# A change to a kernel

A Trainium2 kernel in raw Bass. Each change is traced through the code before it is run; then its result is given, and at the end why.

## The kernel

This version passes the check below. Parts that the changes do not touch are left out, as marked.

~~~python
import concourse.bass as bass
from concourse import mybir
from contextlib import ExitStack
P = 128
B, N, D = 8, 512, 512
HKV, R, HD = 4, 4, 32
DFF = 2048
TT = N // P
KD = D // P
NJ = DFF // P
RING = 3
WEIGHTS_AHEAD = 2
NC = 4 * KD
SH1, SC1, SH2, SC2 = (i * KD for i in range(4))
EPS = 1e-5
# ... lines 16 to 23 stand in the diff
    (0, 1): ("", "", "VT", ""),
    (0, 2): ("T1", "T2", "", ""),
    (0, 3): ("", "T3", "Ka", ""),
    (1, 0): ("Kb", "", "Kc", "Kd O0abc"),
    (1, 1): ("O0d", "", "O1a", "O1b"),
    (1, 2): ("", "O1c", "O1d Q0ab", "Q0c"),
    (1, 3): ("Q0d", "", "O2a", ""),
    (2, 0): ("O2b", "O2c", "", "O2d"),
    (2, 1): ("", "", "O3a", "O3b"),
    (2, 2): ("O3c", "O3d Q1a", "", ""),
    (2, 3): ("", "Q1b", "Q1c", "Q1d"),
    (3, 0): ("", "Q2a", "Q2b", "Q2c"),
    (3, 1): ("", "", "Q2d", "Va"),
    (3, 2): ("", "Vb", "Vc", ""),
    (3, 3): ("", "Vd", "", ""),
}
LAST_FILL = {
# ... lines 41 to 43 left out
    (0, 3): ("", "", "T0", ""),
# ... lines 45 to 79 left out
def parts_of(token):
# ... lines 81 to 83 left out
    return name, ["abcd".index(c) for c in token[len(name):]]
def fill(n, has_last, has_next):
    if n < 0 or n >= BEATS:
        return []
    slot, r = divmod(n, R)
    found = [parts_of(token) for token in (FILL if has_next else LAST_FILL)[divmod(slot, TT)][r].split()]
    return [(name, quarters) for name, quarters in found if has_last or name[0] != "O"]
def ended(n, has_last, has_next):
# ... lines 92 to 102 stand in the diff
class Units:
    def __init__(self, order, base):
        self.at = {name: i for i, name in enumerate(order)}
        self.order, self.base = order, base
# ... lines 107 to 110 left out
    def taken(self, name):
        who = TAKER[name[0]]
        mine = [n for n in self.order if TAKER[n[0]] == who]
        return self.base[who] + (mine.index(name) + 1)
    def after(self):
        return {k: self.base[k] + n for k, n in sizes(self.order).items()}
def sizes(order):
    return {"all": len(order), "act": sum(TAKER[n[0]] == "act" for n in order),
            "dve": sum(TAKER[n[0]] == "dve" for n in order)}
# ... lines 120 to 146 left out
def layer_kernel(nc, x, cond, wq, wk, wv, wo, w1, b1, w2, b2, wc, bc, out):
# ... lines 148 to 153 left out
    def as_f32(ap):
        return ap.bitcast(f32)
    with ExitStack() as ctx:
        def sb(stack, name, shape, dt=f32):
            return stack.enter_context(nc.sbuf_tensor(name, shape, dt))
        def ps(stack, name, shape, dt=f32):
            return stack.enter_context(nc.psum_tensor(name, shape, dt))
        def sem(name):
            return ctx.enter_context(nc.semaphore(name))
# ... lines 163 to 176 left out
        gate_now = sb(ctx, "gate_now", [P, D])
        gated = [sb(ctx, f"gated{i}", [P, D]) for i in range(2)]
        x1_stored = sem("x1_stored")
        w_loaded = [sem(f"w_ring{i}") for i in range(RING)]
        def load_weights(sp, j):
            sp.dma_start(as_f32(spare[j % RING][0][:, :]), w1[j * P:j * P + P, :]).then_inc(w_loaded[j % RING], 16)
# ... lines 183 to 186 left out
        with attn_ctx:
# ... lines 188 to 191 left out
            first, store_x1, banks_taken, banks_count = attention(
                nc, f32, f32r, ALU, ACT, AX, sb, ps, sem, as_f32, seq_dram, ident, cond_cols, bias_cols, neg_half, norm_bufs,
                norm_sems, spare, resid, gate_now, gated, x1_stored, load_weights, wk_t, wv_t, x, cond, wq, wk, wv, wo,
                b1, wc, bc, x1_dram, gate_dram)
        second, turn_weights, weights_high, weights_low = mlp(nc, f32, f32r, ALU, ACT, sb, ps, sem, as_f32, seq_dram, ident, cond_cols, bias_cols, neg_half, norm_bufs,
                     spare, resid, gate_now, gated, store_x1, x1_stored, banks_taken, banks_count, w_loaded, load_weights, b2, x1_dram, gate_dram, out)
        with nc.Block() as block:
            @block.sync
            def _(sp):
# ... lines 201 to 203 left out
            def _(pool):
# ... lines 205 to 207 left out
            def _(act):
# ... lines 209 to 211 left out
            def _(dve):
# ... lines 213 to 215 left out
            def _(pe):
                first[4](pe, turn_weights)
                second[4](pe)
def attention(nc, f32, f32r, ALU, ACT, AX, sb, ps, sem, as_f32, seq_dram, ident, cond_cols, bias_cols, neg_half, norm_bufs,
              norm_sems, spare, resid, gate_now, gated, x1_stored, load_weights, wk_t, wv_t, x, cond, wq, wk, wv, wo,
              b1, wc, bc, x1_dram, gate_dram):
    xa, stats, mean_var, var_eps, rstd, shift_col, cond_now, h = norm_bufs
    x_loaded, stats_done, moments_done, eps_added, rstd_ready, shift_ready, normed = norm_sems
    with ExitStack() as st:
        k_part, q_part = spare[0], spare[1:]
        scaled_mean = sb(st, "scaled_mean", [P, TT])
        v_full = sb(st, "v_full", [P, N])
        v = sb(st, "v", [P, TT, P])
        k_stack = sb(st, "k_stack", [P, HKV, N], f32r)
        q_stack = sb(st, "q_stack", [P, HKV, R, N], f32r)
        neg_max = sb(st, "neg_max", [P, 2, ROWS])
        max_row = [sb(st, f"max_row{i}", [ROWS, P], f32r) for i in range(2)]
        probs = [sb(st, f"probs{i}", [P, R, N]) for i in range(TT)]
        probs_sum = sb(st, "probs_sum", [P, R, N])
        ones = sb(st, "ones", [P, HD])
        inverse = sb(st, "inverse", [P, N])
        attn_raw = sb(st, "attn_raw", [P, N])
        attn = [sb(st, f"attn{i}", [P, HKV + 1, N], f32r) for i in range(2)]
        key_bank = [ps(st, f"key_bank{i}", [P, N]) for i in range(2)]
        row_bank = [ps(st, f"row_bank{i}", [P, N]) for i in range(2)]
# ... lines 241 to 247 stand in the diff
        c_row = silu_row = v_full[0:B, :]
        raw = {"c0": probs[0][:, :, :], "c1": probs[1][:, :, :], "q": probs[2][:, :, :], "c2": probs[3][:, :, :],
# ... lines 250 to 263 stand in the diff
        cond_copied = sem("cond_copied")
        modulated, h_hi, k_hi, q_hi = sem("modulated"), sem("h_hi"), sem("k_hi"), sem("q_hi")
        k_stacked = [sem(f"k_stacked{g}") for g in range(HKV)]
        q_stacked = [[sem(f"q_stacked{i}{r}") for r in range(R)] for i in range(2)]
# ... lines 268 to 275 left out
        cond_bank, small_bank = sum_bank, pv_bank
        SILU_AT, B1_AT = len(TURNED) * KD * B, len(TURNED) * KD * B + KD * B
        proj_ready = sem("proj_ready")
        proj_taken = {"act": sem("proj_taken_act"), "dve": sem("proj_taken_dve")}
# ... lines 280 to 290 stand in the diff
            return w_banks[u % RAW if u < EARLY else u % 2]
        def w_back(u):
            return max([p for p in range(u) if w_bank(p) is w_bank(u)], default=None)
# ... lines 294 to 303 stand in the diff
        STACKED = 3 * 16
        def group_no(b, g):
            return b * HKV + g
        def attn_at(i, b, g):
            if b == B - 1:
                return wq_t[i][:, g, :]
            return attn[i][:, HKV if b % 2 == 1 and g == 0 else g, :]
        def gpsimd_last(g, u):
            sums = [(g * GROUP + (kt + 1) * R, "sum", kt) for kt in range(1, adds_in(B - 1) + 1)]
            ends = [(n + 2, "resid", int(name[1])) for n in range(BEATS) for name in ended(n, True, False) if name[0] == "O"]
            return sorted(sums + [e for e in ends if e[0] // GROUP == g or (g == HKV - 1 and e[0] >= BEATS)])
        def adds_in(b):
            return TT - 2 if b == B - 1 else TT - 1
# ... lines 317 to 322 left out
        def exps_no(b, g, kt):
            return b * (HKV * TT * R) + (g * TT + kt) * R
# ... lines 325 to 344 left out
        def on_sync(sp):
            def load_x(src, b):
                sp.dma_start(xa[:, :, :], seq_dram(src, b)).then_inc(x_loaded, 16)
            def load_resid(b):
                if b > 0:
                    sp.wait_ge(x1_stored, b * 16)
                sp.dma_start(gate_now[:, :], gate_dram[bass.ds(b, 1), 0, :].partition_broadcast(P)
                             .rearrange("p a d -> p (a d)")).then_inc(gate_loaded, 16)
                sp.dma_start(resid[:, :, :], seq_dram(x, b)).then_inc(resid_loaded, 16)
            def stack_k(g):
                for row, part in ((0, 0), (1, 0), (2, 1)):
                    sp.dma_start(as_f32(k_stack[HD * row:HD * row + HD, g, :]),
                                 as_f32(k_part[part][HD * g:HD * g + HD, :])).then_inc(k_stacked[g], 16)
            def stack_q(u, g):
                sp.wait_ge(proj_taken["dve"], u.taken(f"Q{g}"))
                for r in range(R):
                    for row, part in ((0, 0), (1, 1), (2, 0)):
                        sp.dma_start(as_f32(q_stack[HD * row:HD * row + HD, g, r, :]),
                                     as_f32(q_part[g % 2][part][HD * r:HD * r + HD, :])).then_inc(q_stacked[g % 2][r], 16)
            def stack_max(b, g):
                sp.wait_ge(row_taken, row_no(b, g, ROWS) + 1)
                for part in range(2):
                    row = as_f32(q_stack[STACK + part:STACK + part + 1, g, :, :])
                    sp.dma_start(row.rearrange("o r n -> o (r n)"), as_f32(max_row[part][:, :])).then_inc(max_stacked, 16)
            def load_raw(name, w):
# ... lines 370 to 382 stand in the diff
                load_x(x, 0)
                load_raw("k", wk)
# ... lines 385 to 400 stand in the diff
                sp.wait_ge(proj_taken["dve"], u.taken("K"))
                stack_k(0)
                stack_q(u, 0)
                stack_k(1)
                stack_q(u, 1)
                stack_max(0, 0)
                stack_k(2)
                sp.wait_ge(part_biased, 6)
# ... lines 409 to 415 stand in the diff
                    sp.wait_ge(keys_scored, exps_no(b, 0, 0))
                stack_k(3)
                stack_q(seq_units(b - 1, b > 1, True) if has_last else before_units(), 2)
                stack_max(b, 1)
# ... lines 420 to 423 left out
                if has_next:
                    sp.wait_ge(proj_ready, u.ready("T3"))
# ... lines 426 to 454 left out
            for b in range(1, B - 2):
                sequence(b, True, True)
            sequence(B - 2, True, True, is_second_last=True)
            sequence(B - 1, True, False)
            after(B - 1)
        def on_gpsimd(pool):
# ... lines 461 to 465 left out
            def add_probs(b, g, kt):
                pool.wait_ge(exp_done, exps_no(b, g, kt) + R)
                if kt > 1:
                    pool.wait_ge(added, adds_no(b, g) + (kt - 1))
                first_in = probs[0] if kt == 1 else probs_sum
                nc.gpsimd.tensor_tensor(probs_sum[:, :, :], first_in[:, :, :], probs[kt][:, :, :],
                                        ALU.add).then_inc(added, 1)
            def add_resid(b, tt, u):
# ... lines 474 to 476 left out
                nc.gpsimd.tensor_tensor(resid[:, tt, :], resid[:, tt, :], gated[tt % 2][:, :],
                                        ALU.add).then_inc(x1_added, 1)
            def before():
                nc.gpsimd.memset(ident[:, :], 0.0).then_inc(ident_zero, 1)
# ... lines 481 to 487 stand in the diff
                pool.wait_ge(consts_ready, 1)
                nc.gpsimd.memset(ones[:, :], 1.0).then_inc(consts_ready, 1)
                rstd_of(0)
                rstd_of(1)
            def sequence(b, has_last, has_next):
                u = seq_units(b, has_last, has_next)
                for g in range(HKV):
                    if has_last or g > 0:
                        pool.wait_ge(sums_ready, group_no(b, g))
                    if not has_next:
                        for _, what, i in gpsimd_last(g, u):
# ... lines 499 to 514 left out
        def on_scalar(act, weights_high):
            def copy_cond(b):
                half = slice(0, 2 * KD) if b < B else slice(2 * KD, NC)
# ... lines 518 to 521 left out
                nc.scalar.activation(cond_now[:, half], cond_cols[:, b % B, half], ACT.Copy).then_inc(cond_copied, 1)
            def add_eps(b):
                act.wait_ge(moments_done, b * TT + TT)
                nc.scalar.activation(var_eps[:, :], mean_var[:, :, 1], ACT.Copy, bias=EPS).then_inc(eps_added, 1)
            def shift_of(b):
                act.wait_ge(mean_scaled, b + 1)
                nc.scalar.activation(shift_col[:, :], scaled_mean[:, :], ACT.Copy, scale=-1.0).then_inc(shift_ready, 1)
# ... lines 529 to 541 left out
            def h_high(b, u, kt):
                act.wait_ge(modulated, b * KD + (kt + 1))
                nc.scalar.activation(h[0][:, kt, :], proj_bank[u.bank(f"T{kt}")][:, :], ACT.Copy).then_inc(h_hi, 1)
            def k_high(b, u, is_first=False):
# ... lines 546 to 548 left out
                nc.scalar.activation(k_part[0][:, :], proj_bank[u.bank("K")][:, :], ACT.Copy).then_inc(k_hi, 1)
# ... lines 550 to 556 left out
            def take_v(u):
                act.wait_ge(proj_ready, u.ready("V"))
                nc.scalar.activation(v_full[:, :], proj_bank[u.bank("V")][:, :], ACT.Copy).then_inc(proj_taken["act"], 1)
            def take_vt(b, u, has_last):
# ... lines 561 to 563 left out
                nc.scalar.activation(v[:, :, :].rearrange("p t n -> p (t n)"), proj_bank[u.bank("VT")][:, :],
                                     ACT.Copy).then_inc(proj_taken["act"], 1)
            def max_high(b, g, is_first=False):
# ... lines 567 to 570 left out
                nc.scalar.activation(max_row[0][:, :], row_bank[g % 2][0:ROWS, 0:P], ACT.Copy).then_inc(max_hi, 1)
            def exp(b, g, kt, r, has_last):
                if r == 0 and (has_last or g > 0):
                    act.wait_ge(pv_done, tile_no(b, g, kt) - (TT - 1))
                    last = (b, g - 1) if g > 0 else (b - 1, HKV - 1)
                    if kt <= adds_in(last[0]):
                        act.wait_ge(added, adds_no(*last) + max(kt, 1))
# ... lines 578 to 580 left out
                nc.scalar.activation(probs[kt][:, r, :], key_bank[r % 2][:, :], ACT.Exp).then_inc(exp_done, 1)
            def copy_pv(b, g, is_first=False):
# ... lines 583 to 585 left out
                nc.scalar.activation(attn_raw[:, :], pv_bank[:, :], ACT.Copy).then_inc(pv_copied, 1)
            def log_sums(b, g, is_first=False):
# ... lines 588 to 591 left out
                nc.scalar.activation(inverse[:, :], sum_bank[:, :], ACT.Ln).then_inc(log_done, 1)
            def invert(b, g):
                act.wait_ge(log_done, group_no(b, g) + 1)
                nc.scalar.activation(inverse[:, :], inverse[:, :], ACT.Exp, scale=-1.0).then_inc(inverse_ready, 1)
            def attn_high(b, g):
                act.wait_ge(attn_scaled, group_no(b, g) + 1)
                nc.scalar.activation(attn_at(0, b, g), sum_bank[:, :], ACT.Copy).then_inc(attn_hi, 1)
            def silu():
                act.wait_ge(c_loaded, 16)
# ... lines 601 to 614 stand in the diff
                for token in FRONT:
                    name = token if token[0] in "WMBXNSrstCb" else parts_of(token)[0]
# ... lines 617 to 622 stand in the diff
                        add_eps(int(token[1]))
                    elif token[0] == "N":
                        shift_of(int(token[1]))
                        for tt in range(TT):
# ... lines 627 to 629 left out
                    elif token[0] == "T":
                        if token == "T0":
# ... lines 632 to 640 left out
            def beat(b, n, u, has_last, has_next):
                g, (kt, r) = n // GROUP, divmod(n % GROUP, R)
# ... lines 643 to 694 left out
        def on_vector(dve, weights_low):
# ... lines 696 to 702 left out
            def h_low(b, kt, u):
                dve.wait_ge(h_hi, b * KD + (kt + 1))
                nc.vector.tensor_tensor(h[1][:, kt, :], proj_bank[u.bank(f"T{kt}")][:, :], as_f32(h[0][:, kt, :]),
                                        ALU.subtract).then_inc(proj_taken["dve"], 1)
            def k_low(b, u):
                dve.wait_ge(k_hi, b + 1)
                nc.vector.tensor_tensor(k_part[1][:, :], proj_bank[u.bank("K")][:, :], as_f32(k_part[0][:, :]),
                                        ALU.subtract).then_inc(proj_taken["dve"], 1)
            def q_low(b, g, u):
                dve.wait_ge(q_hi, group_no(b, g) + 1)
                nc.vector.scalar_tensor_tensor(out=q_part[g % 2][1][:, :], in0=proj_bank[u.bank(f"Q{g}")][:, :],
                                               scalar=SCORE_SCALE, in1=as_f32(q_part[g % 2][0][:, :]),
                                               op0=ALU.mult, op1=ALU.subtract).then_inc(proj_taken["dve"], 1)
# ... lines 716 to 719 left out
            def max_low(b, g):
                dve.wait_ge(max_hi, group_no(b, g) + 1)
                nc.vector.tensor_tensor(max_row[1][:, :], row_bank[g % 2][0:ROWS, 0:P],
                                        as_f32(max_row[0][:, :]), ALU.subtract).then_inc(row_taken, 1)
            def refine(b, g):
                dve.wait_ge(inverse_ready, group_no(b, g) + 1)
                nc.vector.tensor_tensor(sum_bank[:, :], sum_bank[:, :], inverse[:, :], ALU.mult).then_inc(sums_taken, 1)
            def reciprocal(b, g):
                dve.wait_ge(sums_taken, group_no(b, g) + 1)
                nc.vector.scalar_tensor_tensor(out=sum_bank[:, :], in0=sum_bank[:, :], scalar=2.0, in1=inverse[:, :],
                                               op0=ALU.subtract, op1=ALU.mult).then_inc(refined_done, 1)
            def divide(b, g):
# ... lines 732 to 734 left out
                nc.vector.scalar_tensor_tensor(out=sum_bank[:, :], in0=attn_raw[:, :], scalar=-1.0, in1=sum_bank[:, :],
                                               op0=ALU.mult, op1=ALU.mult).then_inc(attn_scaled, 1)
            def add_probs(b, g, kt):
# ... lines 738 to 741 left out
                dve.wait_ge(exp_done, exps_no(b, g, kt) + R)
                first_in = probs[0] if kt == 1 else probs_sum
                nc.vector.tensor_tensor(probs_sum[:, :, :], first_in[:, :, :], probs[kt][:, :, :],
                                        ALU.add).then_inc(added, 1)
            def attn_low(b, g):
                dve.wait_ge(attn_hi, group_no(b, g) + 1)
                nc.vector.tensor_tensor(attn_at(1, b, g), sum_bank[:, :], as_f32(attn_at(0, b, g)),
                                        ALU.subtract).then_inc(attn_split, 1)
            def gate(b, tt, u, bank=None):
                dve.wait_ge(proj_ready, u.ready(f"O{tt}"))
                if tt == 0:
                    dve.wait_ge(gate_loaded, b * 16 + 16)
                if tt >= 2:
# ... lines 755 to 775 stand in the diff
                nc.vector.tensor_scalar(cond_cols[:, :, n * KD:n * KD + KD],
                                        small_bank[:, n * KD * B:(n + 1) * KD * B].rearrange("p (k b) -> p b k", k=KD),
                                        1.0 if i in (1, 4) else 0.0, None, ALU.add).then_inc(cols_taken, 1)
            def before():
                u = before_units()
# ... lines 781 to 789 stand in the diff
                    elif token[0] == "C":
                        take_columns(int(token[1]))
                    elif token[0] == "X":
                        b = int(token[1])
# ... lines 794 to 799 left out
                    elif token == "b1":
                        dve.wait_ge(b1_turned, 1)
                        nc.vector.tensor_copy(bias_cols[:, :], small_bank[:, B1_AT:B1_AT + NJ]).then_inc(b1_taken, 1)
# ... lines 803 to 863 left out
        def on_tensor(pe, turn_weights):
# ... lines 865 to 873 left out
            def part_product(bank, lhs, rhs, tiles):
                for kt in tiles:
                    for i, j in ((0, 0), (0, 1), (1, 0)):
                        last = nc.tensor.matmul(bank, lhs(i, kt), rhs(j, kt), start=(kt == 0 and (i, j) == (0, 0)),
                                                stop=(kt == KD - 1 and (i, j) == (1, 0)))
                if KD - 1 in tiles:
                    last.then_inc(proj_ready, 1)
            def turn_x(b, kt, u):
                bank = room(u, f"T{kt}")
                for tt in range(TT):
                    if kt == 0:
                        pe.wait_ge(normed, b * TT + (tt + 1))
                    last = nc.tensor.transpose(bank[:, tt * P:tt * P + P], xa[:, tt, kt * P:kt * P + P], ident[:, :])
                last.then_inc(proj_ready, 1)
            def turn_v(u, v_taken):
                bank = room(u, "VT")
                pe.wait_ge(proj_taken["act"], v_taken)
                for tt in range(TT):
                    last = nc.tensor.transpose(bank[:, tt * P:tt * P + P], v_full[:, tt * P:tt * P + P], ident[:, :])
                last.then_inc(proj_ready, 1)
# ... lines 894 to 927 left out
            def scores(b, g, kt, r, has_last):
# ... lines 929 to 932 left out
                nc.tensor.matmul(key_bank[r % 2][:, :], k_stack[0:SHIFT, g, kt * P:kt * P + P],
                                 q_stack[0:SHIFT, g, r, :], start=True, stop=True).then_inc(keys_scored, 1)
            def values(b, g, kt, is_first=False):
                pe.wait_ge(exp_done, exps_no(b, g, kt) + R)
                if kt == 0 and not is_first:
                    pe.wait_ge(pv_copied, group_no(b, g))
                for r in range(R):
                    last = nc.tensor.matmul(pv_bank[HD * r:HD * r + HD, :], v[:, kt, g * HD:g * HD + HD],
                                            probs[kt][:, r, :], start=(kt == 0), stop=(kt == TT - 1))
                last.then_inc(pv_done, 1)
            def sums(b, g, is_first=False):
# ... lines 944 to 946 left out
                summed = [probs_sum] + ([probs[TT - 1]] if adds_in(b) < TT - 1 else [])
                if len(summed) > 1:
                    pe.wait_ge(exp_done, exps_no(b, g, TT - 1) + R)
                for i, tile in enumerate(summed):
                    for r in range(R):
                        last = nc.tensor.matmul(sum_bank[HD * r:HD * r + HD, :], ones[:, :], tile[:, r, :],
                                                start=(i == 0), stop=(i == len(summed) - 1))
                last.then_inc(sums_ready, 1)
            def turn_silu():
                pe.wait_ge(ident_ready, 1)
                pe.wait_ge(silu_done, 1)
                for kt in range(KD):
                    last = nc.tensor.transpose(small_bank[:, SILU_AT + kt * B:SILU_AT + kt * B + B],
                                               silu_row[:, kt * P:kt * P + P], ident[0:B, 0:B])
                last.then_inc(silu_turned, 1)
# ... lines 962 to 986 stand in the diff
                pe.wait_ge(part_biased, i + 1)
# ... lines 988 to 994 stand in the diff
                last.then_inc(cols_turned, 1)
            def before():
                u = before_units()
                for token in FRONT:
                    if token == "S":
                        turn_silu()
                    elif token[0] == "W":
                        turn_weight(token)
                    elif token[0] == "M":
                        multiply(token)
                    elif token[0] == "C":
                        turn_columns(int(token[1]))
# ... lines 1007 to 1013 stand in the diff
                        pe.wait_ge(cols_taken, len(TURNED))
                        nc.tensor.transpose(small_bank[:, B1_AT:B1_AT + NJ], b1_rows[:, :],
                                            ident[0:NJ, 0:NJ]).then_inc(b1_turned, 1)
# ... lines 1017 to 1033 left out
                pe.wait_ge(part_biased, 6)
# ... lines 1035 to 1087 left out
def mlp(nc, f32, f32r, ALU, ACT, sb, ps, sem, as_f32, seq_dram, ident, cond_cols, bias_cols, neg_half, norm_bufs,
        spare, resid, gate_now, gated, store_x1, x1_stored, banks_taken, banks_count, w_loaded, load_weights, b2, x1_dram, gate_dram, out):
    xb, stats, mean_var, var_eps, rstd, shift_col, cond_now, h = norm_bufs
    with ExitStack() as st:
# ... lines 1092 to 1105 left out
        w_turned, w_hi, w_split = sem("w_turned2"), sem("w_hi2"), sem("w_split2")
# ... lines 1107 to 1117 left out
        def weights_high(act, j):
            act.wait_ge(w_turned, 2 * j + 1)
            nc.scalar.activation(w1_t[0][:, :, j * P:j * P + P], turn_bank(j, 0)[:, :].rearrange("p (k n) -> p k n", k=KD),
                                 ACT.Copy).then_inc(w_hi, 1)
            act.wait_ge(w_turned, 2 * j + 2)
            nc.scalar.activation(w2_t[0][:, j, :], turn_bank(j, 1)[:, :], ACT.Copy).then_inc(w_hi, 1)
        def weights_low(dve, j):
            dve.wait_ge(w_hi, 2 * j + 1)
            nc.vector.tensor_tensor(w1_t[1][:, :, j * P:j * P + P], turn_bank(j, 0)[:, :].rearrange("p (k n) -> p k n", k=KD),
                                    as_f32(w1_t[0][:, :, j * P:j * P + P]), ALU.subtract).then_inc(w_split, 1)
            dve.wait_ge(w_hi, 2 * j + 2)
            nc.vector.tensor_tensor(w2_t[1][:, j, :], turn_bank(j, 1)[:, :], as_f32(w2_t[0][:, j, :]),
                                    ALU.subtract).then_inc(w_split, 1)
        def turn_weights(pe, j):
            pe.wait_ge(w_loaded[j % RING], 32 * (j // RING) + 32)
            if j > 0:
                pe.wait_ge(w_split, 2 * j - 1)
            for kt in range(KD):
                last = nc.tensor.transpose(turn_bank(j, 0)[:, kt * P:kt * P + P], w1_in[j % RING][:, kt * P:kt * P + P], ident[:, :])
            last.then_inc(w_turned, 1)
            if j > 0:
                pe.wait_ge(w_split, 2 * j)
            for o in range(KD):
                last = nc.tensor.transpose(turn_bank(j, 1)[:, o * P:o * P + P], w2_in[j % RING][:, o * P:o * P + P], ident[:, :])
            last.then_inc(w_turned, 1)
        def on_sync(sp):
            def body(b, is_first, has_next):
                if is_first:
# ... lines 1146 to 1152 left out
                    sp.wait_ge(x1_stored, B * 16)
# ... lines 1154 to 1157 left out
                sp.dma_start(gate_now[:, :], gate_dram[bass.ds(b, 1), 1, :].partition_broadcast(P).rearrange("p a d -> p (a d)")).then_inc(gate_loaded, 16)
# ... lines 1159 to 1161 left out
            def load_ring(j):
                sp.wait_ge(w_turned, 2 * (j - RING) + 2)
# ... lines 1164 to 1179 left out
        def on_gpsimd(pool):
# ... lines 1181 to 1183 left out
            def bias_resid(b, is_first):
# ... lines 1185 to 1189 left out
                nc.gpsimd.tensor_tensor(gated_b2[:, :], b2_rows[:, :], gate_now[:, :], ALU.mult).then_inc(b2_gated, 1)
                pool.wait_ge(b2_gated, b + 1)
                pool.wait_ge(resid_loaded, b * 16 + 16)
                for tt in range(TT):
                    nc.gpsimd.tensor_tensor(resid[:, tt, :], resid[:, tt, :], gated_b2[:, :], ALU.add).then_inc(resid_biased, 1)
            def body(b, is_first, has_next):
# ... lines 1196 to 1198 left out
                for tt in range(TT if has_next else POOL_TILES):
# ... lines 1200 to 1202 left out
                    nc.gpsimd.tensor_tensor(y[:, tt, :], y[:, tt, :], resid[:, tt, :], ALU.add).then_inc(y_added, 1)
            sequences(pool, body)
        def on_scalar(act):
# ... lines 1206 to 1217 left out
            def h_high(b, kt):
# ... lines 1219 to 1221 left out
                nc.scalar.activation(h[0][:, kt, :], turn[kt % 2][:, :], ACT.Copy).then_inc(h_hi, 1)
# ... lines 1223 to 1226 left out
            def hidden_high(b, j, is_first):
# ... lines 1228 to 1232 left out
                nc.scalar.activation(hidden[j % 2][0][:, :], up[j % 2][:, :], ACT.Copy).then_inc(hid_hi, 1)
# ... lines 1234 to 1252 left out
        def on_vector(dve):
# ... lines 1254 to 1258 left out
            def next_moments(b):
# ... lines 1260 to 1262 left out
                nc.vector.tensor_scalar(var_eps[:, :], mean_var[:, :, 1], EPS, None, ALU.add).then_inc(eps_added, 1)
# ... lines 1264 to 1310 left out
        def on_tensor(pe):
            PASSES = ((0, 0), (0, 1), (1, 0))
            def turn_next_x(b, kt, is_first):
# ... lines 1314 to 1319 left out
                for tt in range(TT):
                    if kt == 0:
                        pe.wait_ge(normed, b * TT + (tt + 1))
                    last = nc.tensor.transpose(turn[kt % 2][:, tt * P:tt * P + P], xb[:, tt, kt * P:kt * P + P], ident[:, :])
                last.then_inc(turned, 1)
            def up_product(b, j, is_first):
# ... lines 1326 to 1331 left out
                for kt in range(KD):
                    if j == 0 and not is_first:
                        pe.wait_ge(h_split, b * KD - KD + (kt + 1))
                    for n, (i, k) in enumerate(PASSES):
                        last = nc.tensor.matmul(up[j % 2][:, :], w1_t[i][:, kt, j * P:j * P + P], h[k][:, kt, :],
                                                start=(kt == 0 and n == 0), stop=(kt == KD - 1 and n == 2))
                last.then_inc(up_ready, 1)
            def down_product(b, j, is_first):
# ... lines 1340 to 1342 left out
                for tt in range(TT):
                    if j == 0 and not is_first:
                        pe.wait_ge(acc_taken, b * TT - TT + (tt + 1))
                    for n, (i, k) in enumerate(PASSES):
                        last = nc.tensor.matmul(acc[tt][:, :], hidden[j % 2][i][:, tt * P:tt * P + P], w2_t[k][:, j, :],
# ... lines 1348 to 1382 left out
~~~

## The check

Each version is built for the chip and then run in the instruction-level simulator with its race detector on. The run must end, and the outputs must be finite and agree with the reference within bounds. A version can fail by a data race, a semaphore race, a deadlock, NaN or inf, wrong values, a read of memory that it has not written, or a refusal by the build. The simulator fills memory that was never written with NaN and refuses most reads of bytes that still belong to an earlier tile.

## Change 1, to the kernel above

~~~diff
--- before.py
+++ after.py
@@ -16,8 +16,7 @@
 SCORE_SCALE = 1.0 / float(HD) ** 0.5
 STACK = 3 * HD
 SHIFT = STACK + 2
-LOW_ROW = 32
-SILU = LOW_ROW + B
+ODD_ROW = 32
 BEATS = HKV * TT * R
 FILL = {
     (0, 0): ("Q3a", "Q3b", "Q3c", "Q3d T0"),
@@ -92,11 +91,10 @@
     return [name for name, quarters in fill(n, has_last, has_next)
             if name == "VT" or name[0] == "T" or KD - 1 in quarters]
 FRONT = """
-S Wc0.0 Wc0.1 Wc0.2 Mc0.0 Wc0.3 Wc1.0 Wc1.1 Mc0.1 Mc0.2 Mc0.3 B0 X0 Wk.0 Wc1.2 C0 Mc1.0 Wc1.3 Mc1.1 Wq.0 Wq.3 Mc1.2
-Mc1.3 B1 N0 Wq.1 Wq.2 C1 Wc2.0 Wc2.1 Wv.0 T0 Mc2.0 Wc2.2 Wo.1 T1 Mc2.1 T2 Wc2.3 Mc2.2 Wc3.0 T3 Wo.2 Wo.0 Ka Mc2.3 B2 Kb
-Kc Kd Q0a Q0b Q0c Q0d Wc3.1 Mc3.0 Wc3.2 Wc3.3 Wo.3 Mc3.1 Mc3.2 Mc3.3 B3 r0 r1 Wc4.0 Q1a r2 r3 Wc4.1 Mc4.0 r4 C3 r5 Wc4.2
-Q1b r6 Wc4.3 Q1c r7 r8 Wc5.0 Mc4.1 Mc4.2 Mc4.3 r9 r10 B4 Q1d Va Wc5.1 Mc5.0 r11 r12 Vb r13 Mc5.1 r14 C4 r15 Wc5.2 b1
-Wc5.3 Vc t s0 Vd Mc5.2 X1 Q2a Mc5.3 s1 Q2b Q2c B5 s2 Q2d N1 s3 s4
+S Wc0.0 Wc0.1 Wc0.2 Wc0.3 Wc1.0 Wc1.1 Mc0.1 Mc0.3 B0 X0 Wk.0 Wc1.2 C0 Wc1.3 Mc1.1 Wq.0 Wq.3 Mc1.3 B1 N0 Wq.1 Wq.2 C1
+Wc2.0 Wc2.1 Wv.0 T0 Wc2.2 Wo.1 T1 Mc2.1 T2 Wc2.3 Wc3.0 T3 Wo.2 Wo.0 Ka Mc2.3 B2 Kb Kc Kd Q0a Q0b Q0c Q0d Wc3.1 Wc3.2
+Wc3.3 Wo.3 Mc3.1 Mc3.3 B3 r0 r1 Wc4.0 Q1a r2 r3 Wc4.1 r4 C3 r5 Wc4.2 Q1b r6 Wc4.3 Q1c r7 r8 Wc5.0 Mc4.1 Mc4.3 r9 r10 B4
+Q1d Va Wc5.1 r11 r12 Vb r13 Mc5.1 r14 C4 r15 Wc5.2 b1 Wc5.3 Vc t s0 Vd X1 Q2a Mc5.3 s1 Q2b Q2c B5 s2 Q2d N1 s3 s4
 """.split()
 FRONT += [f"s{i}" for i in range(5, 16)]
 RAW, EARLY = 4, 22
@@ -241,7 +239,8 @@
         proj_bank = [ps(st, f"proj_bank{i}", [P, N]) for i in range(2)]
         pv_bank = ps(st, "pv_bank", [P, N])
         sum_bank = ps(st, "sum_bank", [P, N])
-        silu_both = sb(st, "silu_both", [P, KD, SILU], f32r)
+        silu_cols = sb(st, "silu_cols", [P, KD, B])
+        cond_w = [sb(st, f"cond_w{i}", [P, D]) for i in range(3)]
         b1_rows = sb(st, "b1_rows", [NJ, P])
         wq_t = [sb(st, f"wq_t{i}", [P, KD, D], f32r) for i in range(2)]
         wo_t = [sb(st, f"wo_t{i}", [P, KD, D], f32r) for i in range(2)]
@@ -250,14 +249,14 @@
                "o": probs[0][:, :, :], "c3": probs_sum[:, :, :], "c4": resid[:, :, :], "c5": probs[1][:, :, :],
                "k": as_f32(spare[2][0][:, :]).rearrange("p (o d) -> p o d", o=1),
                "v": as_f32(spare[2][1][:, :]).rearrange("p (o d) -> p o d", o=1)}
-        wc_t = [[q_stack[:, 3, 0, :], q_stack[:, 3, 3, :]], [q_stack[:, 3, 1, :], q_stack[:, 2, 2, :]],
-                [q_stack[:, 3, 2, :], q_stack[:, 2, 3, :]]]
-        cond_rows = [t[0:B, :] for t in (gate_now[:, :], v[:, :, :].rearrange("p t n -> p (t n)"), gated[0][:, :], inverse[:, :],
-                                      attn_raw[:, :], gated[1][:, :])]
+        early = [v[:, :, :].rearrange("p t n -> p (t n)"), attn_raw[:, :], v_full[:, :]] + [t[:, :] for t in cond_w]
+        late = [probs[2][:, r, :] for r in range(R)] + [t[:, :] for t in cond_w[:2]]
+        cond_rows = [t[0:B, :] for t in (gate_now[:, :], inverse[:, :], gated[0][:, :], gate_now[:, :], inverse[:, :], gated[1][:, :])]
         w_dst = {"q": wq_t, "k": wk_t, "v": wv_t, "o": wo_t}
         weights = [t[1:].split(".") for t in FRONT if t[0] == "W"]
         weights = [(which, int(kt)) for which, kt in weights]
         products = [u for u, (which, _) in enumerate(weights) if which[0] == "c"]
+        split = [u for u, (which, _) in enumerate(weights) if which[0] != "c"]
         TURNED = [0, 1, 3, 4]
         row_ready, row_taken = sem("row_ready"), sem("row_taken")
         consts_ready = sem("consts_ready")
@@ -280,11 +279,11 @@
         ident_zero, ident_ready, half_ready = sem("ident_zero"), sem("ident_ready"), sem("half_ready")
         c_loaded, b1_loaded = sem("c_loaded"), sem("b1_loaded")
         bias_loaded = [sem(f"bias_loaded{i}") for i in range(6)]
-        raw_loaded = {n: sem(f"raw_loaded_{n}") for n in raw}
-        silu_zero, silu_done, silu_turned, silu_hi, silu_split = (sem("silu_zero"), sem("silu_done"), sem("silu_turned"),
-                                                                  sem("silu_hi"), sem("silu_split"))
-        w_turned, w_hi, w_split, multiplied = sem("w_turned"), sem("w_hi"), sem("w_split"), sem("multiplied")
-        high_added, part_biased = sem("high_added"), sem("part_biased")
+        raw_loaded = {n: sem(f"raw_loaded_{n}") for n in raw if n != "c0"}
+        first_loaded = [sem(f"first_loaded{i}") for i in range(2)]
+        silu_done, silu_turned, silu_taken = sem("silu_done"), sem("silu_turned"), sem("silu_taken")
+        w_turned, w_hi, w_split, w_copied, multiplied = sem("w_turned"), sem("w_hi"), sem("w_split"), sem("w_copied"), sem("multiplied")
+        even_added, part_biased = sem("even_added"), sem("part_biased")
         cols_turned, cols_taken, b1_turned, b1_taken = sem("cols_turned"), sem("cols_taken"), sem("b1_turned"), sem("b1_taken")
         gates_stored = sem("gates_stored")
         def w_bank(u):
@@ -294,10 +293,15 @@
         def w_of(token):
             which, kt = token[1:].split(".")
             return weights.index((which, int(kt)))
+        def cond_tile(n):
+            return (early if n < 3 * KD else late)[n % len(early)]
+        def cond_tile_back(n):
+            return max([p for p in range(n) if cond_tile(p) is cond_tile(n)], default=None)
+        def weights_taken(eng, upto):
+            eng.wait_ge(w_copied, sum(u < upto for u in products))
+            eng.wait_ge(w_split, sum(u < upto for u in split))
         def unit_dst(u, half):
             which, kt = weights[u]
-            if which[0] == "c":
-                return wc_t[products.index(u) % 3][half]
             if which in "qo":
                 return w_dst[which][half][:, kt, :]
             return w_dst[which][half][:, :, :].rearrange("p k n -> p (k n)")
@@ -370,13 +374,17 @@
                 sp.dma_start(raw[name], w.rearrange("(o p) i -> p o i", p=P)).then_inc(raw_loaded[name], 16)
             def load_part(i):
                 load_raw(f"c{i}", wc[D * i:D * i + D, :])
+            def load_first_part():
+                for i in range(2):
+                    cols = slice(i * D // 2, i * D // 2 + D // 2)
+                    sp.dma_start(raw["c0"][:, :, cols], wc[0:D, cols].rearrange("(o p) i -> p o i", p=P)).then_inc(first_loaded[i], 16)
             def load_bias(i):
                 sp.dma_start(cond_rows[i], bc[D * i:D * i + D].rearrange("(a d) -> a d", a=1).partition_broadcast(B)
                              .rearrange("p a d -> p (a d)")).then_inc(bias_loaded[i], 16)
             def before():
                 u = before_units()
                 sp.dma_start(c_row, cond).then_inc(c_loaded, 16)
-                load_part(0)
+                load_first_part()
                 load_bias(0)
                 load_bias(1)
                 load_part(1)
@@ -385,16 +393,18 @@
                 load_raw("v", wv)
                 load_raw("q", wq)
                 load_part(2)
+                load_bias(2)
+                load_bias(5)
                 sp.wait_ge(w_turned, w_of("Wc0.3") + 1)
                 load_raw("o", wo)
-                load_bias(2)
                 load_part(3)
+                load_part(4)
+                sp.wait_ge(cols_turned, 1)
                 load_bias(3)
-                load_part(4)
-                load_bias(4)
                 sp.wait_ge(w_turned, w_of("Wc1.3") + 1)
                 load_part(5)
-                load_bias(5)
+                sp.wait_ge(cols_turned, 2)
+                load_bias(4)
                 sp.dma_start(b1_rows[:, :], b1.rearrange("(j p) -> j p", p=P)).then_inc(b1_loaded, 16)
                 sp.wait_ge(proj_ready, u.ready("T3"))
                 load_x(x, 1)
@@ -409,7 +419,7 @@
                 for i, part in enumerate((2, 5)):
                     sp.dma_start(gate_dram[:, i, :], cond_rows[part]).then_inc(gates_stored, 16)
                 sp.wait_ge(gates_stored, 32)
-                sp.wait_ge(multiplied, len(products))
+                sp.wait_ge(multiplied, len(products) // 2)
             def sequence(b, has_last, has_next, is_second_last=False):
                 u = seq_units(b, has_last, has_next)
                 if has_last:
@@ -481,7 +491,6 @@
                 pool.wait_ge(ident_zero, 1)
                 nc.gpsimd.affine_select(out=ident[:, :], in_=ident[:, :], compare_op=ALU.not_equal, fill=1.0,
                                         base=0, pattern=[[-1, P]], channel_multiplier=1).then_inc(ident_ready, 1)
-                nc.gpsimd.memset(as_f32(silu_both[:, :, :]), 0.0).then_inc(silu_zero, 1)
                 nc.gpsimd.memset(neg_half[:, :], -0.5).then_inc(half_ready, 1)
                 pool.wait_ge(half_ready, 1)
                 nc.gpsimd.memset(as_f32(k_stack[STACK:SHIFT, :, :]), 1.0).then_inc(consts_ready, 1)
@@ -601,14 +610,18 @@
                 nc.scalar.activation(silu_row, c_row, ACT.Silu).then_inc(silu_done, 1)
                 nc.scalar.preload_act_table_set("natural_log_exp_and_others")
                 act.wait_ge(silu_turned, 1)
-                act.wait_ge(silu_zero, 1)
-                nc.scalar.activation(silu_both[:, :, 0:B], small_bank[:, SILU_AT:SILU_AT + KD * B]
-                                     .rearrange("p (k b) -> p k b", k=KD), ACT.Copy).then_inc(silu_hi, 1)
+                nc.scalar.activation(silu_cols[:, :, :], small_bank[:, SILU_AT:SILU_AT + KD * B]
+                                     .rearrange("p (k b) -> p k b", k=KD), ACT.Copy).then_inc(silu_taken, 1)
+            def copy_weight(token):
+                u = w_of(token)
+                n = products.index(u)
+                act.wait_ge(w_turned, u + 1)
+                if cond_tile_back(n) is not None:
+                    act.wait_ge(multiplied, cond_tile_back(n) // 2 + 1)
+                nc.scalar.activation(cond_tile(n), w_bank(u)[:, :], ACT.Copy).then_inc(w_copied, 1)
             def weight_high(token):
                 u = w_of(token)
                 act.wait_ge(w_turned, u + 1)
-                if u in products and products.index(u) >= 3:
-                    act.wait_ge(multiplied, products.index(u) - 2)
                 nc.scalar.activation(unit_dst(u, 0), w_bank(u)[:, :], ACT.Copy).then_inc(w_hi, 1)
             def before():
                 u = before_units()
@@ -617,6 +630,8 @@
                     ends = token[0] in "KQV" and KD - 1 in parts_of(token)[1]
                     if token == "S":
                         silu()
+                    elif token[:2] == "Wc":
+                        copy_weight(token)
                     elif token[0] == "W":
                         weight_high(token)
                     elif token[0] == "X":
@@ -755,21 +770,16 @@
                     dve.wait_ge(x1_added, b * TT + (tt - 1))
                 nc.vector.tensor_tensor(gated[tt % 2][:, :], (bank or proj_bank[u.bank(f"O{tt}")])[:, :], gate_now[:, :],
                                         ALU.mult).then_inc(proj_taken["dve"], 1)
-            def silu_low():
-                dve.wait_ge(silu_hi, 1)
-                nc.vector.tensor_tensor(silu_both[:, :, LOW_ROW:SILU], small_bank[:, SILU_AT:SILU_AT + KD * B]
-                                        .rearrange("p (k b) -> p k b", k=KD), as_f32(silu_both[:, :, 0:B]),
-                                        ALU.subtract).then_inc(silu_split, 1)
             def weight_low(token):
                 u = w_of(token)
-                dve.wait_ge(w_hi, u + 1)
+                dve.wait_ge(w_hi, split.index(u) + 1)
                 nc.vector.tensor_tensor(unit_dst(u, 1), w_bank(u)[:, :], as_f32(unit_dst(u, 0)), ALU.subtract).then_inc(w_split, 1)
             def add_bias(i):
-                dve.wait_ge(multiplied, i * KD + KD)
+                dve.wait_ge(multiplied, i * KD // 2 + KD // 2)
                 dve.wait_ge(bias_loaded[i], 16)
-                nc.vector.tensor_tensor(cond_rows[i], cond_bank[0:B, :], cond_rows[i], ALU.add).then_inc(high_added, 1)
-                dve.wait_ge(high_added, i + 1)
-                nc.vector.tensor_tensor(cond_rows[i], cond_bank[LOW_ROW:SILU, :], cond_rows[i], ALU.add).then_inc(part_biased, 1)
+                nc.vector.tensor_tensor(cond_rows[i], cond_bank[0:B, :], cond_rows[i], ALU.add).then_inc(even_added, 1)
+                dve.wait_ge(even_added, i + 1)
+                nc.vector.tensor_tensor(cond_rows[i], cond_bank[ODD_ROW:ODD_ROW + B, :], cond_rows[i], ALU.add).then_inc(part_biased, 1)
             def take_columns(i):
                 n = TURNED.index(i)
                 dve.wait_ge(cols_turned, n + 1)
@@ -781,9 +791,7 @@
                 for token in FRONT:
                     name = token if token[0] in "WMBXNSrstCb" else parts_of(token)[0]
                     ends = token[0] in "KQV" and KD - 1 in parts_of(token)[1]
-                    if token == "S":
-                        silu_low()
-                    elif token[0] == "W":
+                    if token[0] == "W" and token[1] != "c":
                         weight_low(token)
                     elif token[0] == "B":
                         add_bias(int(token[1]))
@@ -962,25 +970,26 @@
             def turn_weight(token):
                 u = w_of(token)
                 which, kt = weights[u]
-                pe.wait_ge(raw_loaded[which], 16)
-                if w_back(u) is not None:
-                    pe.wait_ge(w_split, w_back(u) + 1)
+                pe.wait_ge(first_loaded[kt * 2 // KD] if which == "c0" else raw_loaded[which], 16)
+                if w_back(u) in products:
+                    pe.wait_ge(w_copied, products.index(w_back(u)) + 1)
+                elif w_back(u) is not None:
+                    pe.wait_ge(w_split, split.index(w_back(u)) + 1)
                 for i in range(KD):
                     src = raw[which][:, 0, i * P:i * P + P] if which in "kv" else raw[which][:, i, kt * P:kt * P + P]
                     last = nc.tensor.transpose(w_bank(u)[:, i * P:i * P + P], src, ident[:, :])
                 last.then_inc(w_turned, 1)
             def multiply(token):
-                u = w_of("W" + token[1:])
-                n = products.index(u)
-                i, kt = divmod(n, KD)
-                pe.wait_ge(w_split, u + 1)
+                n = products.index(w_of("W" + token[1:])) // 2
+                i, half = divmod(n, KD // 2)
+                pe.wait_ge(w_copied, 2 * n + 2)
                 if n == 0:
-                    pe.wait_ge(silu_split, 1)
-                if kt == 0 and i > 0:
+                    pe.wait_ge(silu_taken, 1)
+                if half == 0 and i > 0:
                     pe.wait_ge(part_biased, i)
-                for half in range(2):
-                    last = nc.tensor.matmul(cond_bank[0:SILU, :], silu_both[:, kt, :], wc_t[n % 3][half],
-                                            start=(kt == 0 and half == 0), stop=(kt == KD - 1 and half == 1))
+                for row, kt in ((0, 2 * half), (ODD_ROW, 2 * half + 1)):
+                    last = nc.tensor.matmul(cond_bank[row:row + B, :], silu_cols[:, kt, :], cond_tile(i * KD + kt),
+                                            start=(half == 0), stop=(half == 1))
                 last.then_inc(multiplied, 1)
             def turn_columns(i):
                 n = TURNED.index(i)
@@ -988,7 +997,7 @@
                 if n > 0:
                     pe.wait_ge(cols_taken, n)
                 else:
-                    pe.wait_ge(silu_split, 1)
+                    pe.wait_ge(silu_taken, 1)
                 for kt in range(KD):
                     last = nc.tensor.transpose(small_bank[:, (n * KD + kt) * B:(n * KD + kt + 1) * B],
                                                cond_rows[i][:, kt * P:kt * P + P], ident[0:B, 0:B])
@@ -1007,7 +1016,7 @@
                     elif token[0] == "r":
                         if token == "r0":
                             pe.wait_ge(consts_ready, 2)
-                            pe.wait_ge(w_split, EARLY)
+                            weights_taken(pe, EARLY)
                         rows(0, 0, int(token[1:]))
                     elif token == "b1":
                         pe.wait_ge(b1_loaded, 16)
~~~

### Trace

1. Hunks in order.
   - Constants: `LOW_ROW`/`SILU` give way to `ODD_ROW = 32`.
   - `FRONT`: only Mcx.1 and Mcx.3 remain; the W tokens keep their order.
   - Buffers: `silu_both` (640 B) becomes `silu_cols` (128 B) plus three `cond_w` (6144 B).
   - `wc_t` in `q_stack` becomes the `early`/`late` tiles; `cond_rows` is remapped; `split` is new.
   - Semaphores: `first_loaded`, `silu_taken`, `w_copied`, `even_added` are new; `silu_zero`, `silu_hi`, `silu_split`, `high_added` go.
   - Helpers: `cond_tile`, `cond_tile_back`, `weights_taken`.
   - Sync: c0 in two halves, bias loads reordered, final `multiplied` count halved.
   - GpSimd: the `silu_both` memset goes.
   - Scalar: `copy_weight`.
   - Vector: `silu_low` goes; `weight_low` and `add_bias` get new counts.
   - Tensor: `turn_weight`, `multiply`, `turn_columns`, and the wait at `r0`.

2. `FRONT` counts. The weights run c0.0-3 (u 0-3), c1.0, c1.1 (4, 5), k (6), c1.2, c1.3 (7, 8), q0, q3, q1, q2 (9-12), c2.0, c2.1 (13, 14), v (15), c2.2 (16), o1 (17), c2.3 (18), c3.0 (19), o2, o0 (20, 21), then c3.1 on. `products` has 24 entries in part and kt order, so product index equals i*KD+kt. `split` has 10 entries.

3. `multiply`: "Mc0.1" has index 1, n = 0, wait `w_copied` 2. "Mc3.1" has index 13, n = 6, wait 14. "Mc5.3" has index 23, n = 11, wait 24. The second W of each pair precedes its M. The last value of `multiplied` is 12; `len(products) // 2` is 12, and `add_bias(5)` waits 10+2 = 12. These agree.

4. The two matmuls of one M write `cond_bank[0:8]` and `[32:40]`, with `start=(half == 0)`. Could the second start erase the first group? The Trainium skill on PSUM states that `first_mm` clears the bank for only the quadrants written. M = 8 at partition 0 is quadrant 0 and at 32 is quadrant 1, so the groups are independent. Half 1 accumulates kt 2 onto kt 0 and kt 3 onto kt 1. `add_bias` adds bias, even rows and odd rows, with `even_added` between: the full sum. The next part starts only after `part_biased` i, so no start overtakes those reads. Operands are f32 on both sides, K = 128, N = 512, output one bank, partition start 32: legal.

5. Tile reuse, early. n = 6 (Wc1.2) has back 0 and waits `multiplied` 1; Mc0.1 is earlier in `FRONT`. n = 8 waits 2 (Mc0.3), n = 10 waits 3 (Mc1.1, before Wc2.2). Late: n = 18 (Wc4.2) has back 12 and waits 7, Mc3.1, which is earlier. n = 20 (Wc5.0) waits 8, Mc3.3. n = 22 (Wc5.2) waits 9, Mc4.1. No cycle between the scalar and tensor queues.

6. `cond_tile_back` compares with `is`. `late[4]` is a fresh `t[:, :]` of `cond_w[0]`, so is n = 16 left without a wait against n = 9, same bytes? Indeed `cond_tile_back(16)` is None if each slice makes a new object. But `copy_weight` waits `w_turned` u+1 for Wc4.0, and its transposes follow Mc2.1, the reader of n = 9, on the tensor queue. The Trainium skill on TensorE says matmuls complete in program order, so that wait covers Mc2.1. n = 17 against n = 10 is covered alike: Mc2.3 precedes Wc4.1. The suspicion closes through `act.wait_ge(w_turned, u + 1)`, although the helper misses the alias.

7. Borrowed tiles.
   - `v_full` holds `silu_row`; n = 2 overwrites it after Wc0.2's transposes, which follow `turn_silu`. `take_v` comes after Vd, later than Mc2.1.
   - `v` is last read as n = 6 by Mc1.1 or Mc1.3; `take_vt` follows the t token.
   - Index 6 is kt 2 of part 1, so that reader is Mc1.3; it is still earlier than t.
   - `attn_raw` is written next from `pv_bank`, after the front.
   - `probs[2]` holds raw q until Wq.2, which is before Wc3.0, whose `w_turned` gates n = 12. The first exp into `probs[2]` follows s8, after Mc5.3 on the tensor queue.

8. `cond_rows`. Parts 0 and 3 share `gate_now`: `load_bias(3)` follows `cols_turned` 1, raised by C0, the last reader of part 0. Parts 1 and 4 share `inverse`: `load_bias(4)` follows `cols_turned` 2, C1. Does `load_resid(0)` overwrite part 3 before C3? Its gate source follows `gates_stored` 32, and the line after waits `multiplied` 12; Mc5.3 comes after C3 and C4. Closed. `inverse` is next written by `log_sums`, reading sums issued after C4.

9. Sync queue for deadlock. Before `cols_turned` 1 it has issued both c0 halves, biases 0, 1, 2, 5, c1, c2, k, v, q, o, c3, c4. X0's load is there too. C0 needs part 0 only. C1 needs c1, bias 1 and earlier tokens. c5 is issued before the second wait. Nothing waited for is behind the wait. The o load overwrites `probs[0]` after Wc0.3; c5 overwrites `probs[1]` after Wc1.3.

10. c0 halves: `kt * 2 // KD` gives 0, 0, 1, 1; transposes read columns kt*128, matching halves of 256. Each half has its own semaphore, so no partial count mixes.

11. Counters. `w_hi` and `w_split` now rise only for `split`, and `weight_low` waits `split.index(u) + 1`. `turn_weight` for u = 22 (bank 0) finds back 20, o2, in `split`: index 8, wait 9. For u = 4 back is 0, a product: `w_copied` 1. `None in products` is False and the `elif` guards it. `weights_taken(pe, 22)` waits 13 copies (c0, c1, c2 and c3.0) and 9 splits, 22 in all. Any `w_split` wait in left-out lines is unseen.

12. Silu. `silu_taken` follows the scalar copy that writes all of `silu_cols`; M n = 0 and C0 wait for it, so C0 does not share `small_bank` with that read. The removed memset's only wait, `silu_zero`, is removed too.

13. Space, in bytes, with `ROWS` = 16 and `wk_t`, `wv_t` inferred as four tensors of 2048. Attention: 112400 for tensors through `attn` plus `b1_rows`, 32768 for `wq_t` and `wo_t`, 8192 for `wk_t`/`wv_t`, 6272 new: 159632. Outer: ident 512, `xa` 8192, h 16384, spare 12288, `resid` 8192, `gate_now` 2048, `gated` 4096, small ones about 830: near 52544. Total about 212176 against about 208 KiB. It fits by roughly 650 B, less some alignment; several sizes are inferred.

14. MLP weights are written ahead during the attention tail, in memory that may alias it. Inserting 5632 B moves `b1_rows`, `wq_t` and `wo_t` upward, if allocation is a stack. `wq_t` (last attn tiles) and `wo_t` previously filled a range of the same 32768 B; the newly live bytes are only above the former end of `wo_t`, about 154000 B from the attention base. The MLP weights total 131072 B, and their first two slices lie lower. The printed lines show no new overlap.

15. Weighing: no fault follows from the printed lines. The riskiest new access is the scalar write to `cond_w[0]` at n = 16, closed by its `w_turned` wait. The remaining risk is the narrow SBUF margin, then an unseen `w_split` wait. The forecast is a pass.

Verdict before the run: it passes the check (chance of passing: 78 in 100).

### Result

The version passed the check.

## Why change 1 passed

A near version failed with a semaphore race:

~~~text
SemaphoreRace: PE (I-6160) waits for semaphore $164 raw_loaded_c0 >= 16, which can be met by SP (I-53) (incremented it to 16) and also by SP (I-54) (incremented it to 32): on hardware the wait may pass after either.
~~~

From that version to this one:

~~~diff
--- before.py
+++ after.py
@@ -280,5 +280,6 @@
         c_loaded, b1_loaded = sem("c_loaded"), sem("b1_loaded")
         bias_loaded = [sem(f"bias_loaded{i}") for i in range(6)]
-        raw_loaded = {n: sem(f"raw_loaded_{n}") for n in raw}
+        raw_loaded = {n: sem(f"raw_loaded_{n}") for n in raw if n != "c0"}
+        first_loaded = [sem(f"first_loaded{i}") for i in range(2)]
         silu_done, silu_turned, silu_taken = sem("silu_done"), sem("silu_turned"), sem("silu_taken")
         w_turned, w_hi, w_split, w_copied, multiplied = sem("w_turned"), sem("w_hi"), sem("w_split"), sem("w_copied"), sem("multiplied")
@@ -377,5 +378,5 @@
                 for i in range(2):
                     cols = slice(i * D // 2, i * D // 2 + D // 2)
-                    sp.dma_start(raw["c0"][:, :, cols], wc[0:D, cols].rearrange("(o p) i -> p o i", p=P)).then_inc(raw_loaded["c0"], 16)
+                    sp.dma_start(raw["c0"][:, :, cols], wc[0:D, cols].rearrange("(o p) i -> p o i", p=P)).then_inc(first_loaded[i], 16)
             def load_bias(i):
                 sp.dma_start(cond_rows[i], bc[D * i:D * i + D].rearrange("(a d) -> a d", a=1).partition_broadcast(B)
@@ -970,5 +971,5 @@
                 u = w_of(token)
                 which, kt = weights[u]
-                pe.wait_ge(raw_loaded[which], 32 if which == "c0" and kt >= KD // 2 else 16)
+                pe.wait_ge(first_loaded[kt * 2 // KD] if which == "c0" else raw_loaded[which], 16)
                 if w_back(u) in products:
                     pe.wait_ge(w_copied, products.index(w_back(u)) + 1)
~~~

The new split of the first weight load is where this could most easily break. `load_first_part` issues two DMAs from SP with no wait between them, and `turn_weight` starts on one half before the other is needed. The kernel holds because each half raises its own semaphore, `first_loaded[i]`, and the reader picks it with `first_loaded[kt * 2 // KD]`. This gives 0, 0, 1, 1 for kt 0 to 3, matching column halves of 256 and transposes that read columns kt*128 onward.

The near version raised `raw_loaded["c0"]` by 16 from both DMAs and waited for 16 or 32. Its message names the PE wait I-6160 for `raw_loaded_c0 >= 16`, which I-53 or I-54 can meet. The deciding rule, that an increment which a wait does not count but which can also meet it must be ordered after that wait or after the increments which it counts, comes from the check's semaphore race and the message. The Trainium skill on DMA gives the chip's reason: two DMAs in flight on one semaphore can fill the count between them from engines that finish early, and completion is not FIFO per issuing engine. The first half could then be read before it has all landed (likely, not run on a chip).

A second risk is `cond_w[0]`, reused at product 16, where the identity test misses product 9. There `act.wait_ge(w_turned, u + 1)` orders the copy after Mc2.1.

The trace in hindsight. Step 10 decided it: "Each half has its own semaphore, so no partial count mixes" is exactly what the near version lacked.

Step 11 is false in "index 8, wait 9". The split order is k, q0, q3, q1, q2, v, o1, o2, so o2 has index 7 and the wait is 8.

Step 9 is false in "C0 needs part 0 only". On the tensor queue Wk.0 and Wc1.2 stand before C0, so k and c1 are needed too; both loads are issued earlier, so the conclusion holds.

The pass settles, for the simulator, the `cond_w` alias of step 6 and the space of step 13. Steps 13 and 14 rested on inferred sizes and an unprinted layout, and step 11 left `w_split` waits in unseen lines open.

To carry over. When one DMA is split into several whose parts are awaited separately, check that each part has its own semaphore, or that a later part's increment is ordered after the wait for the earlier part or after the earlier part's increment, and that the reader's index picks the part holding the bytes it reads.
